# A change to a kernel

A Trainium2 kernel in raw Bass. Each change is traced through the code before it is run; then its result is given, and at the end why.

## The inputs

The reference program's inputs, by name, type and shape:

~~~text
x: float32 [6250, 64]
src: int32 [206250]
dst: int32 [206250]
edge_attr_16: float32 [206250, 16]
edge_attr_32: float32 [206250, 32]
edge_attr_64: float32 [206250, 64]
edge_type_8: int32 [206250]
L0_gnn_q1_w: float32 [64, 64]
L0_gnn_q1_b: float32 [64]
L0_gnn_k1_w: float32 [64, 64]
L0_gnn_k1_b: float32 [64]
L0_gnn_v1_w: float32 [64, 64]
L0_gnn_v1_b: float32 [64]
L0_gnn_e1_w: float32 [32, 64]
L0_gnn_s1_w: float32 [64, 64]
L0_gnn_s1_b: float32 [64]
L0_gnn_q2_w: float32 [64, 64]
L0_gnn_q2_b: float32 [64]
L0_gnn_k2_w: float32 [64, 64]
L0_gnn_k2_b: float32 [64]
L0_gnn_v2_w: float32 [64, 64]
L0_gnn_v2_b: float32 [64]
L0_gnn_e2_w: float32 [32, 64]
L0_gnn_s2_w: float32 [64, 64]
L0_gnn_s2_b: float32 [64]
L0_gnn_skip_w: float32 [128, 64]
L0_gnn_skip_b: float32 [64]
L1_gnn_basis: float32 [3, 4, 64, 64]
L1_gnn_comp: float32 [3, 8, 4]
L1_gnn_root: float32 [3, 64, 64]
L1_gnn_bias: float32 [3, 64]
L2_gnn_W1: float32 [64, 128]
L2_gnn_b1: float32 [128]
L2_gnn_ln_g: float32 [128]
L2_gnn_ln_b: float32 [128]
L2_gnn_W2: float32 [128, 64]
L2_gnn_b2: float32 [64]
L2_gnn_eps: float32 [1]
L3_gnn_W_l: float32 [64, 64]
L3_gnn_b_l: float32 [64]
L3_gnn_W_r: float32 [64, 64]
L3_gnn_W_e: float32 [16, 64]
L3_gnn_b_e: float32 [64]
~~~

## The kernel

This version passes the check below. Parts that the changes do not touch are left out, as marked.

~~~python
from contextlib import ExitStack, contextmanager
import concourse.bass as bass
from concourse import mybir
F32 = mybir.dt.float32
BF16 = mybir.dt.bfloat16
I32 = mybir.dt.int32
ALU = mybir.AluOpType
ACT = mybir.ActivationFunctionType
AX = mybir.AxisListType
P = 128
D = 64
N = 6250
E = 206250
SLOTS = 16
HALF = SLOTS // 2
GROUP = 4
GROUPS = SLOTS // GROUP
TURNS = -(-E // (P * SLOTS))
T = TURNS * SLOTS
ROW = SLOTS * P
NT = 50
NROWS = NT * P
CHUNKS = 16
CW = 404
NCOLS = CHUNKS * CW
RELS = 8
# ... lines 27 to 32 stand in the diff
assert NROWS >= N + 1 + P and NCOLS >= N + P
WIDTHS = [
    ("kv1", 128), ("qq1", 96), ("comb1", 64), ("self1", 64),
    ("kv2", 128), ("qq2", 96), ("comb2", 64), ("self2", 64),
    ("skip_h1", 64), ("skip_h2", 64),
    ("root0", 64), ("root1", 64), ("root2", 64),
# ... lines 39 to 45 stand in the diff
_at = 0
for _name, _w in WIDTHS:
    WCOL[_name] = (_at, _w)
    _at += _w
WTOTAL = _at
class Buffers:
    def __init__(self, nc, ctx):
        def sb(name, shape, dt):
            return ctx.enter_context(nc.sbuf_tensor(name, shape, dt))
        self.node_a = sb("node_a", [P, NCOLS], F32)
        self.node_b = sb("node_b", [P, NCOLS], F32)
        self.query = sb("query", [P, NCOLS], F32)
        self.acc = sb("acc", [P, N + GROUP * P + 2], F32)
# ... lines 59 to 61 left out
        self.src_ids = sb("src_ids", [P, T + SLOTS], I32)
        self.rel_ids = sb("rel_ids", [P, T + SLOTS], I32)
        self.dst_off = sb("dst_off", [P, T + SLOTS], F32)
        self.rel_wt = sb("rel_wt", [P, T + SLOTS], F32)
        self.is_last = sb("is_last", [P, T], F32)
        self.score = sb("score", [P, T + SLOTS], F32)
# ... lines 68 to 71 left out
        self.ids = sb("ids", [P, SLOTS], I32)
        self.edge_t = sb("edge_t", [P, ROW], F32)
        self.hot = sb("hot", [P, 4, P], F32)
        self.bcast_w = sb("bcast_w", [2, P], BF16)
        self.psum = ctx.enter_context(nc.psum_tensor("psum", [P, 8, 512], F32))
    def w(self, name, rows=P):
        a, n = WCOL[name]
        return self.weights[0:rows, a:a + n]
    def ident(self, n=P):
# ... lines 81 to 83 left out
def stage(nc):
    before = nc.snapshot_sems()
    with ExitStack() as ctx:
        yield ctx
    nc.clear_and_free_semaphores(nc.allocated_since(before))
    nc.all_engine_barrier()
def tiles_of(g):
    return range(g * GROUP, (g + 1) * GROUP)
def sems(nc, ctx, *names):
    return [nc.alloc_semaphore(name=f"{n}_{nc.next_id()}") for n in names]
def by_slot(columns):
    return columns[:, 0:T].rearrange("p (i u) -> p u i", u=SLOTS)
def load_inputs(nc, b, io):
    with stage(nc) as ctx:
        loaded, chain, folded, kept = sems(nc, ctx, "in_loaded", "in_chain", "in_folded", "in_kept")
        basis = b.acc[0:D, 0:LAYERS * BASES * D].rearrange("c (l b h) -> c l b h", l=LAYERS, b=BASES)
        comp = b.acc[0:D, LAYERS * BASES * D:LAYERS * BASES * D + LAYERS * RELS * BASES]
        block = ctx.enter_context(nc.Block())
        @block.sync
        def _(sp):
            sp.dma_start(b.weights[:, :], io["weights"]).then_inc(loaded, 16)
            sp.dma_start(b.acc[0:D, 0:LAYERS * BASES * D], io["basis"]).then_inc(loaded, 16)
            sp.dma_start(comp, io["comp"]).then_inc(loaded, 16)
            sp.dma_start(b.node_a[0:D + 1, :], io["x_t"]).then_inc(loaded, 16)
            sp.dma_start(b.x[:, :], io["x_rows"]).then_inc(loaded, 16)
            sp.dma_start(b.src_ids[:, :], io["src_lane"]).then_inc(loaded, 16)
            sp.dma_start(b.rel_ids[:, :], io["type_lane"]).then_inc(loaded, 16)
            sp.dma_start(b.window[:, :], io["window"]).then_inc(loaded, 16)
            sp.wait_ge(loaded, 128)
        @block.tensor
        def _(pe):
            pe.wait_ge(loaded, 128)
            for n in (1, 2):
                pe.matmul(b.psum[0:65, n, 0:32], lhsT=b.w(f"q{n}_t", D), rhs=b.w(f"e{n}_t", D),
                          start=True, stop=True).then_inc(folded, 1)
        @block.vector
        def _(dve):
            done = [0]
            def link(ins):
                done[0] += 1
                ins.then_inc(chain, 1)
                dve.wait_ge(chain, done[0])
            dve.wait_ge(loaded, 128)
# ... lines 127 to 143 left out
            dve.memset(b.node_b[64:65, :], 1.0).then_inc(kept, 1)
            dve.memset(b.bcast_w[0:2, :], 1.0).then_inc(kept, 1)
            dve.wait_ge(kept, 2)
            dve.memset(b.bcast_w[0:1, :], float(P)).then_inc(kept, 1)
# ... lines 148 to 154 left out
def carry_rows(pe, b, cols, n, carry_ready, carry_turned, k):
    pe.wait_ge(carry_ready, 2 * k + 1)
    for j in range(2):
        ins = pe.transpose(b.psum[0:n, 4 + j, 0:TURNS], cols[0:TURNS, j, 0:n], b.ident(TURNS))
    ins.then_inc(carry_turned, 1)
    pe.wait_ge(carry_ready, 2 * k + 2)
    pe.transpose(b.psum[0:TURNS, 7, 0:n], b.hot[0:n, 2, 0:TURNS], b.ident(n)).then_inc(carry_turned, 1)
# ... lines 162 to 180 left out
        ins = pe.transpose(b.psum[:, u // 4, (u % 4) * P:(u % 4) * P + TURNS],
                           source[:, u * P:(u + 1) * P], b.ident(TURNS))
# ... lines 183 to 187 left out
def edge_tables(nc, b, io, rows_dram):
    with stage(nc) as ctx:
        loaded, chain, ready, turned, carry_ready, carry_turned, stored = sems(
# ... lines 191 to 202 left out
        total = b.edge_t[0:TURNS, :]
# ... lines 204 to 209 left out
        block = ctx.enter_context(nc.Block())
        @block.sync
        def _(sp):
            sp.dma_start(dst_i, io["dst_turn"]).then_inc(loaded, 16)
            sp.dma_start(kind_i, io["type_turn"]).then_inc(loaded, 16)
            sp.wait_ge(ready, 1)
            sp.dma_start(src_i, io["src_turn"]).then_inc(loaded, 16)
            sp.wait_ge(ready, 5)
            sp.dma_start(rows_dram[0].rearrange("(i e) -> i e", i=TURNS), rows_hi).then_inc(stored, 16)
            sp.dma_start(rows_dram[1].rearrange("(i e) -> i e", i=TURNS), rows_lo).then_inc(stored, 16)
            sp.wait_ge(stored, 32)
        @block.tensor
        def _(pe):
            lanes_from_turns(pe, b, this, ready, 1, turned)
            lanes_from_turns(pe, b, ahead, ready, 2, turned)
            carry_rows(pe, b, cols[:, 0], RELS, carry_ready, carry_turned, 0)
            carry_rows(pe, b, cols[:, 1], RELS, carry_ready, carry_turned, 1)
            lanes_from_turns(pe, b, total, ready, 4, turned)
        @block.vector
        def _(dve):
            done = [0]
            def link(ins):
                done[0] += 1
                ins.then_inc(chain, 1)
                dve.wait_ge(chain, done[0])
            dve.wait_ge(loaded, 32)
# ... lines 236 to 291 left out
def node_rows(nc, b, source, weights, ncols, rows, table):
    with stage(nc) as ctx:
        staged, made, copied, gate = sems(nc, ctx, "nr_staged", "nr_made", "nr_copied", "nr_gate")
        stored = sems(nc, ctx, *[f"nr_stored{u}" for u in range(NODE_SLOTS)])
# ... lines 296 to 298 left out
        block = ctx.enter_context(nc.Block())
        @block.scalar
        def _(act):
            with act.Fori(0, turns) as i:
                for u in range(NODE_SLOTS):
                    n = i * NODE_SLOTS + u
                    act.wait_ge(made, n + 1)
                    act.sem_inc(gate, 1)
                    act.copy(b.edge_t[0:rows, u * P:(u + 1) * P],
                             source[0:rows, bass.ds(n * P, P)]).then_inc(staged, 1)
        @block.tensor
        def _(pe):
            pe.sem_inc(made, NODE_SLOTS)
            with pe.Fori(0, turns) as i:
                for u in range(NODE_SLOTS):
                    n = i * NODE_SLOTS + u
                    pe.wait_ge(staged, n + 1)
                    pe.wait_ge(copied, n + 1)
                    pe.matmul(b.psum[:, u, 0:ncols], lhsT=b.edge_t[0:rows, u * P:(u + 1) * P],
                              rhs=weights, start=True, stop=True).then_inc(made, 1)
        @block.vector
        def _(dve):
            dve.sem_inc(copied, NODE_SLOTS)
            with dve.Fori(0, turns) as i:
                for u in range(NODE_SLOTS):
                    n = i * NODE_SLOTS + u
                    dve.wait_ge(made, NODE_SLOTS + n + 1)
                    dve.wait_ge(stored[u], 16 * i + 16)
                    dve.tensor_copy(out[:, u, :], b.psum[:, u, 0:ncols]).then_inc(copied, 1)
# ... lines 328 to 342 left out
        block = ctx.enter_context(nc.Block())
        @block.tensor
        def _(pe):
            with pe.Fori(0, CHUNKS // 2) as i:
                for u in range(2):
                    pe.wait_ge(copied, 2 * i + u + 1)
                    pe.sem_inc(gate, 1)
                    pe.matmul(b.psum[0:96, u, 0:CW], lhsT=weights,
                              rhs=source[0:D + 1, bass.ds((2 * i + u) * CW, CW)],
                              start=True, stop=True).then_inc(made, 1)
        @block.scalar
        def _(act):
            act.sem_inc(copied, 2)
            with act.Fori(0, CHUNKS // 2) as i:
                for u in range(2):
                    act.wait_ge(made, 2 * i + u + 1)
                    act.sem_inc(gate, 1)
                    act.copy(b.query[0:96, bass.ds((2 * i + u) * CW, CW)],
                             b.psum[0:96, u, 0:CW]).then_inc(copied, 1)
def first_ids(act, b, index, ids):
    for g in range(GROUPS):
        mine = slice(g * GROUP, (g + 1) * GROUP)
# ... lines 365 to 368 left out
def edge_scores(nc, b, io, table, values):
    with stage(nc) as ctx:
        ids, turned, keyed, scored, picked, gate, offs, kept = sems(
# ... lines 372 to 377 left out
        block = ctx.enter_context(nc.Block())
        @block.gpsimd
        def _(pool):
            with pool.Fori(0, TURNS) as i:
                for g in range(GROUPS):
# ... lines 383 to 388 left out
                    for u in tiles_of(g):
                        pool.indirect_dma_start(
                            out=b.ring[:, u, :], out_offset=None, in_=table,
                            in_offset=bass.IndirectOffsetOnAxis(ap=b.ids[:, u:u + 1], axis=0)).then_inc(got[g], 16)
# ... lines 393 to 415 left out
        def score(pe, i, g, starts):
# ... lines 417 to 436 left out
        def _(pe):
            pe.sem_inc(turned, GROUPS)
            pe.sem_inc(scored, GROUPS)
            turn_keys(pe, 0, 0)
            with pe.Fori(0, TURNS - 1) as i:
                pe_turn(pe, i, False)
            pe_turn(pe, TURNS - 1, True)
# ... lines 444 to 471 left out
def softmax_parts(nc, b, io):
    with stage(nc) as ctx:
        loaded, chain, turned, ready, carry_ready, carry_turned, shifted, raised = sems(
# ... lines 475 to 482 left out
        block = ctx.enter_context(nc.Block())
        @block.sync
        def _(sp):
            sp.dma_start(dst, io["dst_turn"]).then_inc(loaded, 16)
        @block.tensor
        def _(pe):
            for u in range(SLOTS):
                ins = pe.transpose(b.psum[0:TURNS, u // 4, (u % 4) * P:(u % 4 + 1) * P],
                                   by_slot(b.score)[:, u, :], b.ident())
            ins.then_inc(turned, 1)
            carry_rows(pe, b, cols[:, 0], 1, carry_ready, carry_turned, 0)
            carry_rows(pe, b, cols[:, 1], 1, carry_ready, carry_turned, 1)
            lanes_from_turns(pe, b, by_turn, raised, 1, turned)
        @block.scalar
        def _(act):
            act.wait_ge(shifted, 1)
            act.activation(by_turn, by_turn, ACT.Exp, scale=float(D) ** -0.5).then_inc(raised, 1)
        @block.vector
        def _(dve):
            done = [0]
            def link(ins):
                done[0] += 1
                ins.then_inc(chain, 1)
                dve.wait_ge(chain, done[0])
# ... lines 507 to 531 left out
ATTEND, RELATE, AVERAGE = range(3)
SUM_ROWS = {ATTEND: 97, RELATE: 64, AVERAGE: 82}
def sum_edges(nc, b, io, what, source):
# ... lines 535 to 537 left out
    with stage(nc) as ctx:
        ids, hot, summed, added, gate, offs, cleared, extra, zeroed = sems(
# ... lines 540 to 547 left out
        block = ctx.enter_context(nc.Block())
        if index is not None:
            @block.gpsimd
            def _(pool):
                with pool.Fori(0, TURNS) as i:
                    for g in range(GROUPS):
# ... lines 554 to 556 left out
                        for u in tiles_of(g):
                            pool.indirect_dma_start(
                                out=b.ring[:, u, 0:D], out_offset=None, in_=source,
                                in_offset=bass.IndirectOffsetOnAxis(ap=b.ids[:, u:u + 1], axis=0)
                            ).then_inc(got[g], 16)
            @block.scalar
            def _(act):
                first_ids(act, b, index, ids)
                with act.Fori(0, TURNS) as i:
                    for g in range(GROUPS):
                        act.wait_ge(summed, GROUPS + i * GROUPS + g + 1)
                        act.sem_inc(gate, 1)
                        next_ids(act, b, index, ids, i, g)
# ... lines 570 to 613 left out
        def make_hots(dve, i, g):
            dve.wait_ge(summed, GROUPS - 2 + i * GROUPS + g + 1)
            for v, u in enumerate(tiles_of(g)):
                if weight is None:
                    ins = dve.tensor_scalar(hots[:, g % 2, v, :], b.w("iota"), off16[:, u:u + 1], None, ALU.is_equal)
                else:
                    ins = dve.tensor_scalar(hots[:, g % 2, v, :], b.w("iota"), off16[:, u:u + 1],
                                            wt16[:, u:u + 1], ALU.is_equal, ALU.mult)
            ins.then_inc(hot, 1)
        def fetch(dve, i):
            dve.tensor_copy(off16, b.dst_off[:, bass.ds(i * SLOTS, SLOTS)]).then_inc(offs, 1)
            if weight is not None:
                dve.tensor_copy(wt16, weight[:, bass.ds(i * SLOTS, SLOTS)]).then_inc(offs, 1)
            else:
                dve.sem_inc(offs, 1)
            dve.wait_ge(offs, 2 * i + 2)
        def mark_last(dve, i, h):
# ... lines 631 to 634 left out
            dve.tensor_tensor(b.ring[:, half, 65:81], feats16[:, half, :],
                              flag.broadcast_to([P, HALF, 16]), ALU.mult).then_inc(extra, 1)
            dve.tensor_copy(b.ring[:, half, 81:82], flag).then_inc(extra, 1)
        @block.vector
        def _(dve):
# ... lines 640 to 643 left out
            dve.memset(b.acc[0:rows, :], 0.0).then_inc(cleared, 1)
            if what != RELATE:
                one = D if what == AVERAGE else 96
                dve.memset(b.ring[:, :, one:one + 1], 1.0).then_inc(cleared, 1)
# ... lines 648 to 652 left out
            with dve.Fori(0, TURNS) as i:
                for g in range(GROUPS):
# ... lines 655 to 659 left out
                    else:
                        dve.wait_ge(hot, (i + 1) * GROUPS)
# ... lines 662 to 666 left out
                    dve.tensor_tensor(place, place, b.psum[0:rows, g % 2, :], ALU.add).then_inc(added, 1)
def divide_sums(nc, b, top, under, least, beside, relu, source, target):
    rows = top.shape[0]
    with stage(nc) as ctx:
        made, read, gate, step = sems(nc, ctx, "ds_made", "ds_read", "ds_gate", "ds_step")
        t = b.edge_t[0:D, 0:2 * CW].rearrange("p (u n) -> p u n", u=2)
        block = ctx.enter_context(nc.Block())
# ... lines 674 to 688 left out
        def _(dve):
            dve.sem_inc(read, 2)
            with dve.Fori(0, CHUNKS // 2) as i:
                for u in range(2):
# ... lines 693 to 699 left out
                    dve.tensor_tensor(t[:, u, :], b.psum[0:D, 4 * u, 0:CW], t[:, u, :], ALU.mult).then_inc(step, 1)
                    dve.wait_ge(step, 4 * n + 3)
                    dve.tensor_tensor(t[:, u, :], t[:, u, :], b.psum[0:D, 4 * u + 2, 0:CW],
                                      ALU.add).then_inc(step, 1)
# ... lines 704 to 706 left out
def add_root(nc, b, root, features):
    with stage(nc) as ctx:
        made, read, gate, step = sems(nc, ctx, "ar_made", "ar_read", "ar_gate", "ar_step")
        t = b.edge_t[0:D, 0:2 * CW].rearrange("p (u n) -> p u n", u=2)
        block = ctx.enter_context(nc.Block())
        @block.tensor
        def _(pe):
            with pe.Fori(0, CHUNKS // 2) as i:
                for u in range(2):
                    pe.wait_ge(read, 2 * i + u + 1)
                    pe.sem_inc(gate, 1)
                    pe.matmul(b.psum[0:D, u, 0:CW], lhsT=root, rhs=features[0:D + 1, bass.ds((2 * i + u) * CW, CW)],
                              start=True, stop=True).then_inc(made, 1)
        @block.vector
        def _(dve):
            dve.sem_inc(read, 2)
            with dve.Fori(0, CHUNKS // 2) as i:
                for u in range(2):
                    n = 2 * i + u
                    dve.wait_ge(made, n + 1)
                    dve.tensor_tensor(t[:, u, :], b.acc[0:D, bass.ds(n * CW, CW)], b.psum[0:D, u, 0:CW],
                                      ALU.add).then_inc(step, 1)
# ... lines 729 to 731 left out
def add_rows(nc, b, parts, relu):
    with stage(nc) as ctx:
        staged, made, added, gate = sems(nc, ctx, "ad_staged", "ad_made", "ad_added", "ad_gate")
# ... lines 735 to 737 left out
        block = ctx.enter_context(nc.Block())
        @block.scalar
        def _(act):
            with act.Fori(0, turns) as i:
                for u in range(NODE_SLOTS):
                    n = i * NODE_SLOTS + u
                    act.wait_ge(made, n + 1)
                    act.sem_inc(gate, 1)
                    for k, (array, rows, _) in enumerate(parts):
                        act.copy(held[0:rows, k, u, :], array[0:rows, bass.ds(n * P, P)]).then_inc(staged, 1)
# ... lines 748 to 760 left out
        def _(dve):
            dve.sem_inc(added, NODE_SLOTS)
            with dve.Fori(0, turns) as i:
                for u in range(NODE_SLOTS):
# ... lines 765 to 767 left out
                    dve.scalar_tensor_tensor(out=xt, in0=b.psum[:, u, 0:D], scalar=0.0 if relu else -BIG,
                                             in1=xt, op0=ALU.max, op1=ALU.add).then_inc(added, 1)
def normalize(dve, link, b, rows, width, spare, stats, act_wait):
# ... lines 771 to 782 left out
def turn_nodes(nc, b, rows, width, turned_to, ones):
    with stage(nc) as ctx:
        staged, made, copied, gate = sems(nc, ctx, "tn_staged", "tn_made", "tn_copied", "tn_gate")
        held = b.edge_t[:, 0:NODE_SLOTS * P].rearrange("p (u n) -> p u n", u=NODE_SLOTS)
        turns = NT // NODE_SLOTS
        block = ctx.enter_context(nc.Block())
        @block.scalar
        def _(act):
            with act.Fori(0, turns) as i:
                for u in range(NODE_SLOTS):
                    n = i * NODE_SLOTS + u
                    act.wait_ge(made, n + 1)
                    act.sem_inc(gate, 1)
                    act.copy(held[:, u, 0:width], rows[:, bass.ds(n * width, width)]).then_inc(staged, 1)
        @block.tensor
        def _(pe):
            pe.sem_inc(made, NODE_SLOTS)
            with pe.Fori(0, turns) as i:
                for u in range(NODE_SLOTS):
                    n = i * NODE_SLOTS + u
                    pe.wait_ge(staged, n + 1)
                    pe.wait_ge(copied, n + 1)
                    pe.sem_inc(gate, 1)
                    pe.transpose(b.psum[0:width, u, 0:P], held[:, u, 0:width], b.ident()).then_inc(made, 1)
# ... lines 807 to 816 left out
def norm_x(nc, b, out):
    with stage(nc) as ctx:
        chain, asked, rooted, stored = sems(nc, ctx, "nx_chain", "nx_asked", "nx_rooted", "nx_stored")
        x = b.x[:, :].rearrange("p (t d) -> p t d", d=D)
        spare = b.acc[:, 0:NT * D].rearrange("p (t d) -> p t d", d=D)
# ... lines 822 to 824 left out
        block = ctx.enter_context(nc.Block())
        @block.vector
        def _(dve):
            done = [0]
            def link(ins):
                done[0] += 1
                ins.then_inc(chain, 1)
                dve.wait_ge(chain, done[0])
# ... lines 833 to 835 left out
            normalize(dve, link, b, x, D, spare, stats, act_wait)
            dve.sem_inc(asked, 1)
        @block.scalar
        def _(act):
            act.wait_ge(asked, 1)
            act.sqrt(var, var).then_inc(rooted, 1)
        @block.sync
        def _(sp):
            sp.wait_ge(asked, 2)
            sp.dma_start(out[0:full * P, :].rearrange("(t p) d -> p t d", p=P), x[:, 0:full, :]).then_inc(stored, 16)
            rest = out.shape[0] - full * P
# ... lines 847 to 856 stand in the diff
        feats = sems(nc, ctx, "me_feats0", "me_feats1")
        windows = sems(nc, ctx, *[f"me_windows{g}" for g in range(GROUPS)])
        sent = sems(nc, ctx, *[f"me_sent{k}" for k in range(COPIES)])
        big = b.query
        o = [0]
# ... lines 862 to 882 stand in the diff
            with sp.Fori(0, TURNS) as i:
                for g in range(GROUPS):
                    starts = [sp.value_load(b.window[0:1, bass.ds(i * SLOTS + u, 1)], min_val=0, max_val=N)
                              for u in tiles_of(g)]
                    h = g // 2
                    half = slice(h * HALF, (h + 1) * HALF)
                    if g % 2 == 0:
                        sp.wait_ge(broadcast, i * GROUPS + g + 2)
                        sp.dma_start(keys[:, half, :].rearrange("o u w -> o (u w)"),
                                     rows_dram[:, bass.ds((i * SLOTS + h * HALF) * 2 * P, HALF * 2 * P)]
# ... lines 893 to 899 stand in the diff
        def bcast(pe, i, g):
# ... lines 901 to 918 stand in the diff
            pe.wait_ge(copied, i * GROUPS + g + 1)
            for v in range(GROUP):
                ins = pe.matmul(b.psum[:, 6 + g % 2, v * D:(v + 1) * D], lhsT=same[:, g % 2, v, :],
                                rhs=msg[:, g % 2, v, :], start=True, stop=True)
            ins.then_inc(joined, 1)
        def pe_turn(pe, i, last, first=False):
            for g in range(GROUPS):
                if g + 1 < GROUPS:
                    bcast(pe, i, g + 1)
                elif not last:
                    bcast(pe, i + 1, 0)
                pick_rows(pe, i, g)
                if g >= 1:
                    join(pe, i, g - 1)
                elif not first:
                    join(pe, i - 1, GROUPS - 1)
# ... lines 935 to 940 stand in the diff
            with pe.Fori(1, TURNS - 1) as i:
                pe_turn(pe, i, False)
            pe_turn(pe, TURNS - 1, True)
            join(pe, TURNS - 1, GROUPS - 1)
# ... lines 945 to 968 stand in the diff
            dve.memset(b.acc[:, 0:NT * D], 0.0).then_inc(zeroed, 1)
# ... lines 970 to 976 stand in the diff
                                  b.psum[:, 4 + g % 2, 0:GROUP * D],
                                  feat[:, g * GROUP:(g + 1) * GROUP, :].rearrange("p u d -> p (u d)"),
# ... lines 979 to 1006 stand in the diff
                    mine = slice(g * GROUP, (g + 1) * GROUP)
                    dve.wait_ge(spread, 2 + n + 1)
# ... lines 1009 to 1016 stand in the diff
            pool.wait_ge(zeroed, 1)
            for c in range(COPIES):
# ... lines 1019 to 1025 stand in the diff
                    pool.wait_ge(ordered, 2 * (i * GROUPS + g) + 2)
                    for v, u in enumerate(tiles_of(g)):
                        if not first or u >= COPIES:
                            pool.wait_ge(sent[u % COPIES], 16 * (i * (SLOTS // COPIES) + u // COPIES))
                        pool.sem_inc(freed, 1)
# ... lines 1031 to 1037 stand in the diff
                pool_turn(i, False)
            for c in range(COPIES):
                pool.wait_ge(sent[c], 16 * (SLOTS // COPIES) * TURNS)
def gather_partials(nc, b, partial):
    with stage(nc) as ctx:
        loaded, chain = sems(nc, ctx, "gp_loaded", "gp_chain")
        total = b.acc[:, 0:NT * D]
        parts = [b.query[:, 0:NT * D], b.query[:, NT * D:2 * NT * D],
                 b.node_b[:, 0:NT * D], b.node_b[:, NT * D:2 * NT * D]]
# ... lines 1047 to 1057 stand in the diff
            def link(ins):
# ... lines 1059 to 1065 stand in the diff
            link(dve.scalar_tensor_tensor(out=total, in0=b.x[:, :], scalar=b.w("eps"), in1=b.x[:, :],
                                          op0=ALU.mult, op1=ALU.add))
            link(dve.tensor_tensor(total, total, parts[0], ALU.add))
def widen(nc, b):
    with stage(nc) as ctx:
        staged, made, copied, gate = sems(nc, ctx, "wi_staged", "wi_made", "wi_copied", "wi_gate")
        held = b.edge_t[:, 0:NODE_SLOTS * P].rearrange("p (u n) -> p u n", u=NODE_SLOTS)
        turns = NT // NODE_SLOTS
        block = ctx.enter_context(nc.Block())
        @block.scalar
        def _(act):
            with act.Fori(0, turns) as i:
                for u in range(NODE_SLOTS):
                    n = i * NODE_SLOTS + u
                    act.wait_ge(made, n + 1)
                    act.sem_inc(gate, 1)
                    act.copy(held[0:D + 1, u, :], b.node_b[0:D + 1, bass.ds(n * P, P)]).then_inc(staged, 1)
# ... lines 1083 to 1093 left out
        def _(dve):
            dve.sem_inc(copied, NODE_SLOTS)
            with dve.Fori(0, turns) as i:
                for u in range(NODE_SLOTS):
                    n = i * NODE_SLOTS + u
                    dve.wait_ge(made, NODE_SLOTS + n + 1)
                    dve.sem_inc(gate, 1)
                    dve.tensor_copy(b.query[:, bass.ds(n * P, P)], b.psum[:, u, 0:P]).then_inc(copied, 1)
def norm_wide(nc, b):
    with stage(nc) as ctx:
        chain, asked, rooted = sems(nc, ctx, "nw_chain", "nw_asked", "nw_rooted")
        z = b.query[:, 0:NT * P].rearrange("p (t d) -> p t d", d=P)
        spare = b.acc[:, 0:NT * P].rearrange("p (t d) -> p t d", d=P)
        stats = b.hot[:, 0, :]
        var = stats[:, NT:2 * NT]
        block = ctx.enter_context(nc.Block())
# ... lines 1110 to 1112 left out
        def _(dve):
            done = [0]
            def link(ins):
                done[0] += 1
                ins.then_inc(chain, 1)
                dve.wait_ge(chain, done[0])
# ... lines 1119 to 1121 left out
            normalize(dve, link, b, z, P, spare, stats, act_wait)
            link(dve.tensor_tensor(z, z, each_node(b.w("ln_g")), ALU.mult))
            link(dve.tensor_tensor(z, z, each_node(b.w("ln_b")), ALU.add))
            link(dve.tensor_scalar(z, z, 0.0, None, ALU.max))
        @block.scalar
        def _(act):
            act.wait_ge(asked, 1)
            act.sqrt(var, var).then_inc(rooted, 1)
def program(nc, io, out):
    def dram(name, shape, dt=F32):
        return nc.dram_tensor(name, shape, dt, kind="Internal").ap()
    kv_table = dram("kv_table", (NROWS, 2 * D))
# ... lines 1134 to 1139 stand in the diff
        b = Buffers(nc, ctx)
        load_inputs(nc, b, io)
        edge_tables(nc, b, io, rows_dram)
        for n, source, target in ((1, b.node_a, b.node_b), (2, b.node_b, b.node_a)):
            node_rows(nc, b, source, b.w(f"kv{n}", 65), 2 * D, 65, kv_table)
            node_query(nc, b, source, b.w(f"qq{n}", 65))
            edge_scores(nc, b, io, kv_table, values)
            softmax_parts(nc, b, io)
            sum_edges(nc, b, io, ATTEND, values)
            divide_sums(nc, b, b.w(f"comb{n}", 97), b.w("pick96", 97), 1e-30,
                        [(b.w(f"self{n}", 65), source, 65)], True, source, target)
        add_rows(nc, b, [(b.node_b, 64, b.w("skip_h1", 64)), (b.node_a, 65, b.w("skip_h2", 65))], True)
        norm_x(nc, b, x_table)
        turn_nodes(nc, b, b.x, D, b.node_a, True)
        for l in range(LAYERS):
            node_rows(nc, b, b.node_a, b.rel_w[:, l * RELS * D:(l + 1) * RELS * D], RELS * D, 64, rel_table)
            sum_edges(nc, b, io, RELATE, rel_table.rearrange("n (r d) -> (n r) d", d=D))
            if l < LAYERS - 1:
# ... lines 1158 to 1164 stand in the diff
        widen(nc, b)
        norm_wide(nc, b)
        turn_nodes(nc, b, b.query, P, b.acc, False)
        add_rows(nc, b, [(b.acc, P, b.w("w2", P)), (b.node_b, 65, b.w("b2", 65))], False)
        norm_x(nc, b, x_table)
        turn_nodes(nc, b, b.x, D, b.node_a, True)
        sum_edges(nc, b, io, AVERAGE, x_table)
        divide_sums(nc, b, b.w("w_l", 82), b.w("pick64", 82), 1.0,
                    [(b.w("w_r", 65), b.node_a, 65), (b.w("w_e", 82), b.acc, 82)], False, b.node_a, b.node_b)
        add_rows(nc, b, [(b.node_b, 64, b.ident(64))], False)
        norm_x(nc, b, out)
def restore_one(nc, b):
    with stage(nc) as ctx:
        (set_,) = sems(nc, ctx, "ro_set")
        block = ctx.enter_context(nc.Block())
        @block.vector
        def _(dve):
            dve.memset(b.node_b[64:65, :], 1.0).then_inc(set_, 1)
def kernel(**inputs):
# ... lines 1184 to 1188 left out
    f4, i4 = np.float32, np.int32
    def lane(values, fill, extra=0):
# ... lines 1191 to 1199 left out
    def put(name, block, row=0, col=0):
        at = WCOL[name][0] + col
        block = np.atleast_2d(block)
        weights[row:row + block.shape[0], at:at + block.shape[1]] = block
# ... lines 1204 to 1230 left out
    put("eps", np.broadcast_to(a["L2_gnn_eps"], (P, 1)))
    put("w_l", a["L3_gnn_W_l"])
    put("w_r", a["L3_gnn_W_r"])
    put("w_r", a["L3_gnn_b_l"], 64)
    put("w_e", a["L3_gnn_W_e"], 65)
    put("w_e", a["L3_gnn_b_e"], 81)
    lanes = np.arange(P, dtype=f4)
    put("pick96", np.ones((1, D), f4), 96)
    put("pick64", np.ones((1, D), f4), 64)
# ... lines 1240 to 1247 stand in the diff
    x_t = np.zeros((D + 1, NCOLS), f4)
    x_t[:D, :N] = x.T
    x_t[D] = 1.0
    dst = turn(a["dst"], N)
    ext = np.concatenate([np.full(1, -1, i4), dst, np.full(1, -1, i4)])
    dst_turn = np.stack([ext[i * ROW:i * ROW + ROW + 2] for i in range(TURNS)])
    ea32_t = np.zeros((32, T * P), f4)
    ea32_t[:, :E] = a["edge_attr_32"].T
# ... lines 1256 to 1273 left out
    io = {k: nc.dram_tensor(f"in_{k}", v.shape, _mybir.dt.from_np(v.dtype), kind="ExternalInput").ap()
# ... lines 1275 to 1279 left out
~~~

## The check

Each version is built for the chip and then run in the instruction-level simulator with its race detector on. The run must end, and the outputs must be finite and agree with the reference within bounds. A version can fail by a data race, a semaphore race, a deadlock, NaN or inf, wrong values, a read of memory that it has not written, or a refusal by the build. The simulator fills memory that was never written with NaN and refuses most reads of bytes that still belong to an earlier tile.

## Change 1, to the kernel above

~~~diff
--- before.py
+++ after.py
@@ -27,6 +27,7 @@
 BASES = 4
 LAYERS = 3
 COPIES = 4
+PARTS = 3
 BIG = 3.0e38
 EPS = 1e-5
 NODE_SLOTS = 5
@@ -39,7 +40,7 @@
     ("w1", 128), ("w2", 64), ("b2", 64), ("ln_g", 128), ("ln_b", 128), ("eps", 1),
     ("w_l", 64), ("w_e", 64), ("w_r", 64),
     ("pick96", 64), ("pick64", 64),
-    ("ident", 128), ("iota", 128), ("below", 128), ("lane", 1), ("trash", 1),
+    ("ident", 128), ("iota", 128), ("below", 128), ("minus_lane", 1), ("one", 1), ("trash", 1),
     ("q1_t", 65), ("e1_t", 32), ("q2_t", 65), ("e2_t", 32),
 ]
 WCOL = {}
@@ -847,10 +848,35 @@
             if rest:
                 sp.dma_start(out[full * P:, :], x[0:rest, full, :]).then_inc(stored, 16)
             sp.wait_ge(stored, 32 if rest else 16)
+def split_x(nc, b, out):
+    with stage(nc) as ctx:
+        chain, split, stored = sems(nc, ctx, "sx_chain", "sx_split", "sx_stored")
+        x = b.x[:, :].rearrange("p (t d) -> p t d", d=D)
+        rest = b.acc[:, 0:NT * D].rearrange("p (t d) -> p t d", d=D)
+        parts = b.query[:, 0:NT * PARTS * D // 2].bitcast(BF16).rearrange("p (t k d) -> p t k d", t=NT, k=PARTS)
+        block = ctx.enter_context(nc.Block())
+        @block.vector
+        def _(dve):
+            done = [0]
+            def link(ins):
+                done[0] += 1
+                ins.then_inc(chain, 1)
+                dve.wait_ge(chain, done[0])
+            link(dve.tensor_copy(parts[:, :, 0, :], x))
+            link(dve.tensor_tensor(rest, x, parts[:, :, 0, :], ALU.subtract))
+            link(dve.tensor_copy(parts[:, :, 1, :], rest))
+            link(dve.tensor_tensor(rest, rest, parts[:, :, 1, :], ALU.subtract))
+            dve.tensor_copy(parts[:, :, 2, :], rest).then_inc(split, 1)
+        @block.sync
+        def _(sp):
+            sp.wait_ge(split, 1)
+            sp.dma_start(out.rearrange("(t p) w -> p t w", p=P), parts.rearrange("p t k d -> p t (k d)")
+                         ).then_inc(stored, 16)
+            sp.wait_ge(stored, 16)
 def scatter_messages(nc, b, io, table, rows_dram, partial):
     with stage(nc) as ctx:
-        broadcast, spread, hot, moved, joined, ordered, offs = sems(
-            nc, ctx, "me_broadcast", "me_spread", "me_hot", "me_moved", "me_joined", "me_ordered", "me_offs")
+        broadcast, spread, apart, hot, moved, joined, ordered, offs = sems(
+            nc, ctx, "me_broadcast", "me_spread", "me_apart", "me_hot", "me_moved", "me_joined", "me_ordered", "me_offs")
         message, relued, copied, zeroed, cleared, freed = sems(
             nc, ctx, "me_message", "me_relued", "me_copied", "me_zeroed", "me_cleared", "me_freed")
         key_rows = sems(nc, ctx, "me_key_rows0", "me_key_rows1")
@@ -862,21 +888,24 @@
         def take(n):
             o[0] += n
             return big[:, o[0] - n:o[0]]
-        win = take(SLOTS * D).rearrange("p (u d) -> p u d", u=SLOTS)
+        win = take(SLOTS * PARTS * D // 2).bitcast(BF16).rearrange("p (u k d) -> p u k d", u=SLOTS, k=PARTS)
         feat = take(SLOTS * D).rearrange("p (u d) -> p u d", u=SLOTS)
         keys = take(ROW)[0:2, :].bitcast(BF16).rearrange("p (u w) -> p u w", u=SLOTS)
-        out_hot = b.hot
+        apart_hot = b.hot[:, 0:2, :].bitcast(BF16).rearrange("p a (v e) -> p (a v) e", e=P)
+        out_hot = b.hot[:, 2:4, :].bitcast(BF16).rearrange("p a (v e) -> p (a v) e", e=P)
         same, before = (b.edge_t[:, k * 2 * GROUP * P:(k + 1) * 2 * GROUP * P].rearrange(
             "p (g u n) -> p g u n", g=2, u=GROUP) for k in range(2))
         msg = take(2 * GROUP * D).rearrange("p (g u d) -> p g u d", g=2, u=GROUP)
-        total = take(2 * GROUP * D).rearrange("p (g u d) -> p g u d", g=2, u=GROUP)
-        src_all, spare_all = b.rel_wt, b.score
+        total = take(GROUPS * GROUP * D).rearrange("p (g u d) -> p g u d", g=GROUPS, u=GROUP)
+        src_all, row_all, spare_all = b.rel_wt, b.node_b[:, 0:T + SLOTS], b.score
+        high_all = b.node_b[:, T + SLOTS:2 * (T + SLOTS)]
         src_f = take(SLOTS)
+        row_f = take(SLOTS)
         spare = take(SLOTS)
         earlier = take(SLOTS)
         moves = take(SLOTS)
         ids = b.ids
-        bc = b.psum[:, 0:4, :].rearrange("p (g q) (v w e) -> p g q v w e", g=2, v=2, w=2)
+        of_src, of_dst = (b.psum[:, 2 * w:2 * w + 2, :].rearrange("p g (v e) -> p g v e", v=GROUP) for w in range(2))
         block = ctx.enter_context(nc.Block())
         @block.sync
         def _(sp):
@@ -893,7 +922,8 @@
                                      ).then_inc(key_rows[h], 16)
                     sp.wait_ge(message, i * GROUPS + g + 1)
                     for v, u in enumerate(tiles_of(g)):
-                        sp.dma_start(win[:, u, :], table[bass.ds(starts[v], P), :]).then_inc(windows[g], 16)
+                        sp.dma_start(win[:, u, :, :].rearrange("p k d -> p (k d)"),
+                                     table[bass.ds(starts[v], P), :]).then_inc(windows[g], 16)
                     if g % 2 == 1:
                         sp.dma_start(feat[:, half, :],
                                      io["ea64"][:, bass.ds(i * SLOTS + h * HALF, HALF), :]).then_inc(feats[h], 16)
@@ -901,18 +931,19 @@
             if g % 2 == 0:
                 pe.wait_ge(key_rows[g // 2], 16 * i + 16)
             pe.wait_ge(spread, i * GROUPS + g + 1)
-            for q in range(2):
-                u = g * GROUP + 2 * q
-                ins = pe.matmul(b.psum[:, 2 * (g % 2) + q, :], lhsT=b.bcast_w[0:2, :],
-                                rhs=keys[0:2, u:u + 2, :].rearrange("p u w -> p (u w)"), start=True, stop=True)
+            pe.wait_ge(hot, i * GROUPS + g + 1)
+            for w, to in enumerate((of_src, of_dst)):
+                ins = pe.matmul(to[:, g % 2, :, :], lhsT=b.bcast_w[0:2, :],
+                                rhs=keys[0:2, g * GROUP:(g + 1) * GROUP, w * P:(w + 1) * P], start=True, stop=True)
             ins.then_inc(broadcast, 1)
         def pick_rows(pe, i, g):
             pe.wait_ge(windows[g], 16 * GROUP * (i + 1))
-            pe.wait_ge(hot, i * GROUPS + g + 1)
+            pe.wait_ge(hot, 2 + i * GROUPS + g + 1)
             pe.wait_ge(message, GROUPS - 2 + i * GROUPS + g + 1)
             for v, u in enumerate(tiles_of(g)):
-                ins = pe.matmul(b.psum[:, 4 + g % 2, v * D:(v + 1) * D], lhsT=out_hot[:, v, :], rhs=win[:, u, :],
-                                start=True, stop=True)
+                for k in range(PARTS):
+                    ins = pe.matmul(b.psum[:, 4 + g % 2, v * D:(v + 1) * D], lhsT=out_hot[:, v, :],
+                                    rhs=win[:, u, k, :], start=(k == 0), stop=(k == PARTS - 1))
             ins.then_inc(moved, 1)
         def join(pe, i, g):
             pe.wait_ge(relued, i * GROUPS + g + 1)
@@ -935,6 +966,7 @@
         @block.tensor
         def _(pe):
             pe.sem_inc(broadcast, GROUPS)
+            pe.sem_inc(moved, 1)
             pe.sem_inc(joined, 2)
             bcast(pe, 0, 0)
             pe_turn(pe, 0, False, True)
@@ -945,24 +977,39 @@
         @block.scalar
         def _(act):
             act.sem_inc(copied, 2)
+            act.sem_inc(hot, 2)
+            def make_hots(i, g):
+                act.wait_ge(broadcast, GROUPS + i * GROUPS + g + 1)
+                act.wait_ge(moved, 1 + i * GROUPS + g)
+                act.activation(apart_hot, of_dst[:, g % 2, :, :], ACT.Abs, bias=b.w("minus_lane")).then_inc(
+                    apart, 1)
+                act.wait_ge(apart, i * GROUPS + g + 1)
+                act.activation(out_hot, apart_hot, ACT.Relu, bias=b.w("one"),
+                               scale=-1.0).then_inc(hot, 1)
             def relu(i, g):
                 act.wait_ge(message, GROUPS + i * GROUPS + g + 1)
                 act.activation(msg[:, g % 2, :, :], msg[:, g % 2, :, :], ACT.Relu).then_inc(relued, 1)
             def copy(i, g):
                 act.wait_ge(joined, 2 + i * GROUPS + g + 1)
-                act.wait_ge(freed, HALF + i * SLOTS + g * GROUP + GROUP)
-                act.copy(total[:, g % 2, :, :], b.psum[:, 6 + g % 2, 0:GROUP * D].rearrange(
+                act.wait_ge(freed, i * SLOTS + g * GROUP + GROUP)
+                act.copy(total[:, g, :, :], b.psum[:, 6 + g % 2, 0:GROUP * D].rearrange(
                     "p (u d) -> p u d", u=GROUP)).then_inc(copied, 1)
-            def act_turn(i, first):
+            def act_turn(i, first, last):
                 for g in range(GROUPS):
                     relu(i, g)
+                    if g + 1 < GROUPS:
+                        make_hots(i, g + 1)
+                    elif not last:
+                        make_hots(i + 1, 0)
                     if g >= 1:
                         copy(i, g - 1)
                     elif not first:
                         copy(i - 1, GROUPS - 1)
-            act_turn(0, True)
-            with act.Fori(1, TURNS) as i:
-                act_turn(i, False)
+            make_hots(0, 0)
+            act_turn(0, True, False)
+            with act.Fori(1, TURNS - 1) as i:
+                act_turn(i, False, False)
+            act_turn(TURNS - 1, False, True)
             copy(TURNS - 1, GROUPS - 1)
         @block.vector
         def _(dve):
@@ -970,7 +1017,7 @@
             dve.sem_inc(spread, 2)
             dve.sem_inc(message, GROUPS)
             def add_feats(i, g):
-                dve.wait_ge(moved, i * GROUPS + g + 1)
+                dve.wait_ge(moved, 1 + i * GROUPS + g + 1)
                 if g % 2 == 0:
                     dve.wait_ge(feats[g // 2], 16 * i + 16)
                 dve.tensor_tensor(msg[:, g % 2, :, :].rearrange("p u d -> p (u d)"),
@@ -979,28 +1026,32 @@
                                   ALU.add).then_inc(message, 1)
             def fetch(i):
                 dve.tensor_copy(src_f, src_all[:, bass.ds(i * SLOTS, SLOTS)]).then_inc(offs, 1)
+                dve.tensor_copy(row_f, row_all[:, bass.ds(i * SLOTS, SLOTS)]).then_inc(offs, 1)
                 dve.tensor_copy(spare, spare_all[:, bass.ds(i * SLOTS, SLOTS)]).then_inc(offs, 1)
+            high_i = high_all.bitcast(I32)
+            dve.tensor_scalar(high_i, b.src_ids[:, :], 7, None, ALU.logical_shift_right).then_inc(offs, 1)
             dve.tensor_copy(src_all[:, :], b.src_ids[:, :]).then_inc(offs, 1)
-            dve.wait_ge(offs, 1)
-            dve.tensor_scalar(spare_all[:, :], src_all[:, :], -1.0, b.w("trash"), ALU.mult, ALU.add).then_inc(offs, 1)
             dve.wait_ge(offs, 2)
+            dve.tensor_scalar(row_all, src_all[:, :], float(NT), None, ALU.mult).then_inc(offs, 1)
+            dve.wait_ge(offs, 3)
+            dve.scalar_tensor_tensor(out=row_all, in0=high_i, scalar=float(1 - P * NT), in1=row_all,
+                                     op0=ALU.mult, op1=ALU.add).then_inc(offs, 1)
+            dve.wait_ge(offs, 4)
+            dve.tensor_scalar(spare_all[:, :], row_all, -1.0, b.w("trash"), ALU.mult, ALU.add).then_inc(offs, 1)
+            dve.wait_ge(offs, 5)
             with dve.Fori(0, TURNS) as i:
                 fetch(i)
-                dve.wait_ge(offs, 2 + 2 * i + 2)
+                dve.wait_ge(offs, 5 + 3 * i + 3)
                 for g in range(GROUPS):
                     n = i * GROUPS + g
                     dve.wait_ge(broadcast, GROUPS + n + 1)
-                    for q in range(2):
-                        ins = dve.tensor_scalar(out_hot[:, 2 * q:2 * q + 2, :], bc[:, g % 2, q, :, 1, :],
-                                                b.w("lane"), None, ALU.is_equal)
-                    ins.then_inc(hot, 1)
                     dve.wait_ge(joined, n + 1)
-                    for v, u in enumerate(tiles_of(g)):
-                        dve.tensor_scalar(same[:, g % 2, v, :], bc[:, g % 2, v // 2, v % 2, 0, :],
-                                          src_f[:, u:u + 1], None, ALU.is_equal)
+                    dve.tensor_tensor(same[:, g % 2, :, :], of_src[:, g % 2, :, :],
+                                      src_f[:, g * GROUP:(g + 1) * GROUP].rearrange("p (u o) -> p u o", o=1)
+                                      .broadcast_to([P, GROUP, P]), ALU.is_equal)
                     for v, u in enumerate(tiles_of(g)):
                         ins = dve.scalar_tensor_tensor(
-                            out=before[:, g % 2, v, :], in0=bc[:, g % 2, v // 2, v % 2, 0, :], scalar=src_f[:, u:u + 1],
+                            out=before[:, g % 2, v, :], in0=of_src[:, g % 2, v, :], scalar=src_f[:, u:u + 1],
                             in1=b.w("below"), op0=ALU.is_equal, op1=ALU.mult, accum_out=earlier[:, u:u + 1])
                     ins.then_inc(spread, 1)
                     add_feats(i, g)
@@ -1009,8 +1060,8 @@
                     dve.scalar_tensor_tensor(out=moves[:, mine], in0=earlier[:, mine], scalar=0.0, in1=spare[:, mine],
                                              op0=ALU.is_gt, op1=ALU.mult).then_inc(ordered, 1)
                     dve.wait_ge(ordered, 2 * n + 1)
-                    dve.wait_ge(freed, HALF + i * SLOTS + g * GROUP)
-                    dve.tensor_tensor(ids[:, mine], moves[:, mine], src_f[:, mine], ALU.add).then_inc(ordered, 1)
+                    dve.wait_ge(freed, i * SLOTS + g * GROUP + GROUP)
+                    dve.tensor_tensor(ids[:, mine], moves[:, mine], row_f[:, mine], ALU.add).then_inc(ordered, 1)
                 dve.wait_ge(ordered, 2 * GROUPS * (i + 1))
         @block.gpsimd
         def _(pool):
@@ -1019,7 +1070,7 @@
                 pool.dma_start(partial[c].rearrange("(p t) d -> p (t d)", p=P),
                                b.acc[:, 0:NT * D]).then_inc(cleared, 16)
             pool.wait_ge(cleared, 16 * COPIES)
-            pool.sem_inc(freed, COPIES + HALF)
+            pool.sem_inc(freed, SLOTS - COPIES)
             def pool_turn(i, first):
                 for g in range(GROUPS):
                     pool.wait_ge(copied, 2 + i * GROUPS + g + 1)
@@ -1031,7 +1082,7 @@
                         pool.indirect_dma_start(
                             out=partial[u % COPIES],
                             out_offset=bass.IndirectOffsetOnAxis(ap=ids[:, u:u + 1], axis=0),
-                            in_=total[:, g % 2, v, :], in_offset=None,
+                            in_=total[:, g, v, :], in_offset=None,
                             compute_op=ALU.add).then_inc(sent[u % COPIES], 16)
             pool_turn(0, True)
             with pool.Fori(1, TURNS) as i:
@@ -1047,11 +1098,9 @@
         block = ctx.enter_context(nc.Block())
         @block.sync
         def _(sp):
-            with sp.Fori(0, NT) as t:
-                for k in range(COPIES):
-                    sp.dma_start(parts[k][:, bass.ds(t * D, D)],
-                                 partial[k][bass.ds(t * P, P), :]).then_inc(loaded, 16)
-            sp.wait_ge(loaded, 16 * COPIES * NT)
+            for k in range(COPIES):
+                sp.dma_start(parts[k], partial[k].rearrange("(p t) d -> p (t d)", p=P)).then_inc(loaded, 16)
+            sp.wait_ge(loaded, 16 * COPIES)
         @block.vector
         def _(dve):
             done = [0]
@@ -1059,7 +1108,7 @@
                 done[0] += 1
                 ins.then_inc(chain, 1)
                 dve.wait_ge(chain, done[0])
-            dve.wait_ge(loaded, 16 * COPIES * NT)
+            dve.wait_ge(loaded, 16 * COPIES)
             link(dve.tensor_tensor(parts[0], parts[0], parts[1], ALU.add))
             link(dve.tensor_tensor(parts[2], parts[2], parts[3], ALU.add))
             link(dve.tensor_tensor(parts[0], parts[0], parts[2], ALU.add))
@@ -1134,6 +1183,7 @@
     values = dram("values", (P, T, D))
     rel_table = dram("rel_table", (NROWS, RELS * D))
     x_table = dram("x_table", (NROWS, D))
+    x_parts = dram("x_parts", (NROWS, PARTS * D), BF16)
     rows_dram = dram("rows_dram", (2, T * 2 * P), BF16)
     partial = [dram(f"partial{k}", (NROWS, D)) for k in range(COPIES)]
     with ExitStack() as ctx:
@@ -1158,7 +1208,8 @@
                 add_root(nc, b, b.w(f"root{l}", 65), b.node_a)
         add_rows(nc, b, [(b.acc, 64, b.ident(64)), (b.node_a, 65, b.w("root2", 65))], False)
         norm_x(nc, b, x_table)
-        scatter_messages(nc, b, io, x_table, rows_dram, partial)
+        split_x(nc, b, x_parts)
+        scatter_messages(nc, b, io, x_parts, rows_dram, partial)
         gather_partials(nc, b, partial)
         restore_one(nc, b)
         turn_nodes(nc, b, b.acc, D, b.node_b, False)
@@ -1240,8 +1291,10 @@
     put("ident", np.eye(P, dtype=f4))
     put("iota", np.broadcast_to(lanes, (P, P)))
     put("below", np.tril(np.ones((P, P), f4), -1))
-    put("lane", lanes[:, None])
-    put("trash", np.arange(N + 1, N + 1 + P, dtype=f4)[:, None])
+    put("minus_lane", -lanes[:, None])
+    put("one", np.ones((P, 1), f4))
+    spare = np.arange(N + 1, N + 1 + P)
+    put("trash", (spare % P * NT + spare // P).astype(f4)[:, None])
     x = a["x"]
     x_pad = np.zeros((NROWS, D), f4)
     x_pad[:N] = x
~~~

### Trace

1. Hunks in order.
 - `PARTS = 3`. The weight column `lane` becomes `minus_lane` and `one` (+4 bytes per partition).
 - New `split_x`: b.x to acc and to bf16 in query; semaphores chain, split, stored.
 - `scatter_messages`: new `apart` semaphore; bf16 `win`, `apart_hot` and `out_hot`; `total` has four groups; `row_f` is new, and `row_all` and `high_all` lie in node_b; of_src is in banks 0-1 and of_dst in banks 2-3.
 - SP loads 192-column windows.
 - bcast does one matmul per half and waits on `hot`; pick_rows does three accumulating matmuls per slot.
 - `moved` starts at 1 and `hot` at 2 (from ACT); ACT gains make_hots.
 - DVE loses the hots, uses one tensor_tensor for `same`, and computes row_all.
 - The `freed` thresholds change.
 - gather_partials becomes four whole DMAs.
 - `x_parts` is added, and `trash` is permuted.

2. Space and shapes. The takes from query are win 1536, feat 1024, keys 2048, msg 512, total 1024 and five of 16 = 80, so 6224 of 6464. In node_b, 2 * 1632 = 3264 of 6464. In split_x, query needs 50*3*32 = 4800 and acc needs 3200 of 6764. hot[:, 0:2, :] as bf16 is [P, 2, 256], which becomes [P, 4, 128]. All fit.

3. split_x: are all parts written before the store? Four linked ops each wait on chain. The fifth increments split, SP waits for `split` 1, then stores. `(t p) w` covers 50*128 = 6400 rows, so every row of x_parts is written, and `stored` 16 is awaited before the stage ends. Three bf16 parts carry about 24 bits of x, so the split costs almost nothing. acc and query are dead there: add_rows has consumed acc, and scatter_messages refills both. Window starts are at most 6250, and 6250+128 = 6378 < 6400.

4. Is node_b live while row_all overwrites it? The last reader was the add_rows after the second layer. gather_partials overwrites it next, restore_one resets row 64, and turn_nodes refills the rest. Closed.

5. Row arithmetic. For src = 128h + l: row = 50*src + h*(1-6400) = 50l + h. Products stay near 312500, below 2^24, so exact. The partial layout `(p t) d` puts row 50p+t on partition p, column block t, which is node 128t+p, the layout of b.x. `trash` uses the same permutation, for 6251..6378. The moves term is trash - row, so ids is trash or row. The shift writes int32 through high_i and the `scalar_tensor_tensor` reads it as int32. The Trainium skill's DVE scalar-operand page says shifts are exact on raw bits and an immediate is a raw pattern there; the encoding of 7 is the builder's.
 offs: shift 1, copy 2, wait 2; multiply 3, wait; combine 4, wait; spare 5, wait. Turn i adds three: the wait is 5+3i+3, 8 at i=0, 158 at i=50 and 308 at i=100. Matches.

6. PSUM layout. Each key slot is 256 wide; the old view took w=0 for source and w=1 for destination. `keys[..., w*P:(w+1)*P]` keeps that. Four slots of 128 fp32 make one 2 KiB bank. Can bcast n overwrite a bank still being read? It waits spread >= n+1 (start 2, so DVE step n-2 finished) and hot >= n+1 (start 2, so make_hots n-2 finished). ACT's Abs read precedes its Relu through `apart`. Both readers are covered.

7. The new hot values. Abs(x - lane) is a non-negative integer; bf16 rounds only above 256 and never down to 1 or below. Relu(1 - that) is 1 or 0, equal to the former is_equal. Scale and `[128,1]` bias are applied as func(scale*in+bias), as the skill's ScalarE page states. PSUM input with bf16 SBUF output is legal.

8. Is single-buffered out_hot overwritten while PE reads it? make_hots n waits moved >= 1+n. Start 1 plus picks 0..n-1 gives exactly 1+n, so all earlier picks are complete. pick n waits hot >= 2+n+1, the Relu of n. For apart_hot, Abs n follows Relu n-1, because pick n-1 had awaited that Relu and `moved` brings it back. Closed by the same wait.

9. Accumulation in bank 4+g%2: the k=0..2 matmuls of one slot finish before the next slot's start=True, so clearing the bank's bits breaks no open sum. Bank reuse: message >= 2+n+1 with start 4 means add_feats n-2 is done. bf16 is used on both operands.

10. Does the new ACT order deadlock? Turn 0: bcast 0 takes spread 2 and hot 2; make_hots 0 sees broadcast 5 and moved 1, hot becomes 3. PE does bcast 1, then pick 0, moved 2. DVE spreads 0 and adds, message 5. ACT relu 0, then make_hots 1 at broadcast 6, moved 2. PE bcast 2 needs spread 3 and hot 3; pick 1 needs hot 4; join 0 needs relued 1. At g=3, make_hots(1,0) needs broadcast 9 (bcasts 0..4) and moved 5 (picks 0..3); PE issues bcast 4 and pick 3 before needing any later hot. In the middle, n=200: DVE waits joined 201, join 198, which PE runs after bcast 200 and pick 199; those need make_hots 198 and 199, after relu 198. No cycle. Last: ACT's loop covers turns 1..99 and prepares (100,0); the final call prepares groups 1 to 3 only, matching PE.

11. freed. An increment for slot s follows completion of slot s-4's DMA. With start 12, a wait for S+4 implies S-8 increments, slots up to S-9, so DMAs up to S-13 are done. ids and total[g] of group S were last read by slots S-16..S-13: exact cover. At S=16 it needs 8 increments, so slots 0..3 are done. Progress: group n needs Pool only through group n-3, whose copy ACT issues before relu n-1. It neither races nor stalls.

12. SP reuse. keys half 0 waits 4i+2, the previous turn's bcasts 0 and 1; half 1 waits 4i+4, all four. The new matmuls stay inside one group. win waits on the message of the same group a turn earlier. Both hold.

13. DVE's removed hot block took no wait with it: broadcast and joined remain. `same` is [P, 4, 128] from PSUM with src_f broadcast, one PSUM tensor input, legal. `same` is reused after join n-2, by joined >= n+1.

14. gather_partials: four disjoint destinations of 3200, total 64 awaited. Left-out lines could still name `lane`; nothing printed does.

15. Weighing: no printed line yields a race, cycle or wrong value. The riskiest access is ACT's rewrite of single-buffered out_hot, closed by `act.wait_ge(moved, 1 + i * GROUPS + g)`. The remaining doubt is builder acceptance of the shift immediate and the multi-dimensional bitcasts. The forecast is a pass.

Verdict before the run: it passes the check (chance of passing: 83 in 100).

### Result

The version passed the check.

## Why change 1 passed

A near version failed with a data race:

~~~text
PsumBankConflict: PSUM bank conflict (core 0): DVE READ(psum) and the earlier Activation READ(psum) both use PSUM bank 0, partitions 0-31, and nothing orders them: the earlier instruction is Activation instruction #3385 and engine DVE is only synchronized with Activation instructions through #3384.
Prior Instruction I-9508 : ACT Activation wait:S[me_moved_8852]>=1 out=[dt.float32@hot_set:[[512, 128], [1, 512]]] in=[dt.float32@psum_set+128:[[4096, 128], [256, 4], [1, 128]], dt.float32@weights_set+2241:[[2438, 128], [1, 1]], 1, 0] func=ActivationFunctionType.Abs  update:S[me_apart_8850]++1
[cut]
~~~

From that version to this one (the hunks that bear on the fault; 11 others are left out):

~~~diff
--- before.py
+++ after.py
@@ -879,5 +906,5 @@
         moves = take(SLOTS)
         ids = b.ids
-        bc = b.psum[:, 0:4, :].rearrange("p n c -> p (n c)").rearrange("p (g v w e) -> p g v w e", g=2, v=GROUP, w=2)
+        of_src, of_dst = (b.psum[:, 2 * w:2 * w + 2, :].rearrange("p g (v e) -> p g v e", v=GROUP) for w in range(2))
         block = ctx.enter_context(nc.Block())
         @block.sync
@@ -905,8 +933,7 @@
             pe.wait_ge(spread, i * GROUPS + g + 1)
             pe.wait_ge(hot, i * GROUPS + g + 1)
-            for q in range(2):
-                u = g * GROUP + 2 * q
-                ins = pe.matmul(b.psum[:, 2 * (g % 2) + q, :], lhsT=b.bcast_w[0:2, :],
-                                rhs=keys[0:2, u:u + 2, :].rearrange("p u w -> p (u w)"), start=True, stop=True)
+            for w, to in enumerate((of_src, of_dst)):
+                ins = pe.matmul(to[:, g % 2, :, :], lhsT=b.bcast_w[0:2, :],
+                                rhs=keys[0:2, g * GROUP:(g + 1) * GROUP, w * P:(w + 1) * P], start=True, stop=True)
             ins.then_inc(broadcast, 1)
         def pick_rows(pe, i, g):
@@ -954,8 +982,8 @@
                 act.wait_ge(broadcast, GROUPS + i * GROUPS + g + 1)
                 act.wait_ge(moved, 1 + i * GROUPS + g)
-                act.activation(out_hot[:, :, :], bc[:, g % 2, :, 1, :], ACT.Abs, bias=b.w("minus_lane")).then_inc(
+                act.activation(apart_hot, of_dst[:, g % 2, :, :], ACT.Abs, bias=b.w("minus_lane")).then_inc(
                     apart, 1)
                 act.wait_ge(apart, i * GROUPS + g + 1)
-                act.activation(out_hot[:, :, :], out_hot[:, :, :], ACT.Relu, bias=b.w("one"),
+                act.activation(out_hot, apart_hot, ACT.Relu, bias=b.w("one"),
                                scale=-1.0).then_inc(hot, 1)
             def relu(i, g):
@@ -1014,10 +1047,10 @@
                     dve.wait_ge(broadcast, GROUPS + n + 1)
                     dve.wait_ge(joined, n + 1)
-                    dve.tensor_tensor(same[:, g % 2, :, :], bc[:, g % 2, :, 0, :],
+                    dve.tensor_tensor(same[:, g % 2, :, :], of_src[:, g % 2, :, :],
                                       src_f[:, g * GROUP:(g + 1) * GROUP].rearrange("p (u o) -> p u o", o=1)
                                       .broadcast_to([P, GROUP, P]), ALU.is_equal)
                     for v, u in enumerate(tiles_of(g)):
                         ins = dve.scalar_tensor_tensor(
-                            out=before[:, g % 2, v, :], in0=bc[:, g % 2, v, 0, :], scalar=src_f[:, u:u + 1],
+                            out=before[:, g % 2, v, :], in0=of_src[:, g % 2, v, :], scalar=src_f[:, u:u + 1],
                             in1=b.w("below"), op0=ALU.is_equal, op1=ALU.mult, accum_out=earlier[:, u:u + 1])
                     ins.then_inc(spread, 1)
~~~

The change gives ACT a PSUM read that DVE formerly made itself: `act.wait_ge(broadcast, ...)` releases ACT's Abs on the same `broadcast` count that releases DVE's `same` and `before`, and nothing orders those reads. The near version ran them over one shared view: its `bc` interleaved source and destination keys, so group 0 filled banks 0 and 1 with both. The message shows it: Abs reads `psum_set+128` with `[256, 4]`, the destination columns, while DVE reads bank 0, synchronized only "through #3384". The DVE instruction is not named; it is likely the `same` compare at group 0.

The deciding rule is on the Trainium skill's PSUM page and in the message: two engines may not use one bank × quadrant at once, read against read and disjoint columns included. This version keeps it with `of_src, of_dst = (b.psum[:, 2 * w:2 * w + 2, :]...`: DVE reads bank g % 2, ACT reads bank 2 + g % 2, and the matmul for each `w` fills one bank. PE's rewriting of both is held by the waits on `spread` and `hot` in bcast. In the kernel before the change, one engine, DVE, read all four key banks. The chip itself was not run.

The trace in hindsight. Steps 1 and 6 set down the deciding layout, source keys in banks 0-1 and destination keys in banks 2-3. But step 6 tested only PE's overwrite against the two readers; it never asked whether ACT and DVE may read together, and step 15 named `out_hot` as the riskiest access. So the real risk was laid out but not closed. The recounts hold: 6224 columns of query, 101 turns, `offs` 8, 158 and 308, and `freed` reaching slot S-13. Step 5 left the shift immediate to the builder and step 15 the bitcasts; the pass settles both for build and simulator. Step 14 left open a hidden use of `lane`, which the successful build also settles.

To carry over. When a read of PSUM moves from one engine to another and both are released by the same semaphore, list the bank each engine reads per group; two reads in one bank and quadrant conflict even at disjoint columns.
